# A change to a kernel

A Trainium2 kernel in Tile for eight cores. Each change is traced through the code before it is run; then its result is given, and at the end why.

## The inputs

From the reference program:

~~~python
kernel_name = 'mk_decoder_postln_d1_seqx_r2_dc2866'
~~~

The reference program's inputs, by name, type and shape, before any split over the cores:

~~~text
x: bfloat16 [16, 256, 512]
ctx_1024: bfloat16 [16, 256, 512]
L0_attn_norm_w: bfloat16 [512]
L0_attn_Wq: bfloat16 [512, 512]
L0_attn_Wk: bfloat16 [512, 512]
L0_attn_Wv: bfloat16 [512, 512]
L0_attn_Wbeta: bfloat16 [8, 512]
L0_attn_bbeta: bfloat16 [8]
L0_attn_Wig: bfloat16 [8, 512]
L0_attn_big: bfloat16 [8]
L0_attn_Wog: bfloat16 [8, 512]
L0_attn_bog: bfloat16 [8]
L0_attn_Wout: bfloat16 [512, 512]
L0_attn_bout: bfloat16 [512]
L0_ffn_gamma: bfloat16 [512]
L0_ffn_beta: bfloat16 [512]
L0_ffn_gate_w: bfloat16 [8, 512]
L0_ffn_w1: bfloat16 [8, 512, 2048]
L0_ffn_b1: bfloat16 [8, 2048]
L0_ffn_w2: bfloat16 [8, 2048, 512]
L0_ffn_b2: bfloat16 [8, 512]
~~~

## The kernel

This version passes the check below.

~~~python
import contextlib
import math
import ml_dtypes
import numpy as np
import concourse.bass as bass
import concourse.tile as tile
from concourse import mybir
from concourse.kernels.custom_comms.operand import get_peer_info
from concourse.libnrt import PhysicalAddress, logical_to_physical_core_id
F32 = mybir.dt.float32
BF = mybir.dt.bfloat16
ALU = mybir.AluOpType
ACT = mybir.ActivationFunctionType
ENG = mybir.EngineType
B, L, D, NH, DH = 16, 256, 512, 8, 64
FF = 2048
KT = D // 128
FT = FF // 128
EPS = 1e-5
def input_shard_spec():
    pair = ("core_b", "hbm")
    return {
        "L0_ffn_w1": (pair, None, None),
        "L0_ffn_b1": (pair, None),
        "L0_ffn_w2": (pair, None, None),
        "L0_ffn_b2": (pair, None),
    }
def _tables():
    bf = ml_dtypes.bfloat16
    half = DH // 2
    inv = 1.0 / 10000.0 ** (np.arange(half, dtype=np.float64) / half)
    ang = np.arange(L, dtype=np.float64)[None, :] * inv[:, None]
    c = np.cos(ang)
    s = np.sin(ang)
    cos = np.concatenate([c, c, c, c], 0)
    sin = np.concatenate([s, s, s, s], 0)
    i = np.arange(128)
    diff = i[None, :] - i[:, None]
    dec0 = np.where(diff >= 0, 0.9 ** np.maximum(diff, 0), 0.0)
    dec1 = 0.9 ** (diff + 128)
    tri = (diff >= 0).astype(np.float64)
    sel = np.zeros((128, 8))
    for q in range(128):
        if q % 32 < 24:
            sel[q, q % 8] = 1.0
    a = np.concatenate([np.eye(128), tri], 1).astype(bf)
    b = np.concatenate([cos, sin, sel, dec0, dec1], 1).astype(bf)
    return a, b
STAGED = [(1, 0, 1), (1, 0, 3), (1, 1, 1), (1, 1, 3)]
PIECES = ((0, 384), (384, 128))
LAST = 3
ORDER = """
wsq01=G wsq00=G nwT sq1=A xt01.0 xt00.0 xt03.0 xt02.0 xt01.1 xt00.1 xt03.1 xt02.1 nwE xe00=V warm0 xe01=A
xe03=V xt11.0 xt11.1 sq2=A xe02=V xt10.0 xt10.1 xt13.0 xt13.1 xe11=V xt12.0 xt12.1 qkq00m0 wgT bgM xe10=A
xe12=V sq0=A wsk01=G wsk00=V wgE bgE sq3=V qkq01m0 qkk00m0 z0 xe13=V lnms z1 rr qkq00m1 wsq10=A wsq11=G zs0
zs1 qkq01m1 rawq00=A zn qkk01m0 wsk11=G ez rawq01=V sp qkk00m1 wsk10=G ls xsq0=V cT xcq0=G F rawk00=A Bp
qkk01m1 Ap cE Aa Bc Ah v1 rawk01=A Ar Am c20=A Al xsk0=V atT xck0=G ve1=A v0 rq00=V atE rq01=V xb2=V ab00
ve0=A c23=V qkk10 xb3=V ex0010 xb1=G rk00=V ex0011 rk01=V qkk11 rawk10=V ex0000 xb0=G ab01 ex0001 rawk11=V S00
se001 ex0110 xck1=V qkq10 se000 ex0100 pr002=V xsk1=G ex0111 pr000=V qkq11 rawq10=A pr003=V pr001=V ex0101
ab10 rawq11=V rs0 ex1010 Y00 se011 xcq1=V ex1011 rk10=G v2 xsq1=V ex1000 ye00=V v3 rk11=G ex1001 rq10=V gs0=A
rq11=V ab11 se010 ve2=V ve3=A S01 se100 ex1110 pr012=V c21=G ex1111 pr010=V ex1100 S11 pr011=V se101 ex1101
pr013=V rs1 se111 sc113 Y01 gs1=A se110 pr112=V sc111 pr113=G ye01=V S10 lastexp pr110=V W1 c22=G pr102=V
sc103 pr111=V pr100=V sc101 pr103=G Y11 ms1 rs2 ye11=A pr101=V rs3 ma1 gs2=A u21 Y10 gs3=A e11 W0 ns1 ye10=A
na1 vx1 W2 pw1 ms0 xn1 ma0 x21=G u20 T10 T11 W3 te11=A te10=V x2b1=V ns0 f1.0 f1.1 e10 ge1.0 na0 f1.2 ms3
ge1.1 f1.3 ge1.2 f1.4 vx0 ge1.3 f1.5 ms2 ge1.4 f1.6 pw0 ge1.5 f1.7 ma3 ge1.6 f1.8 ma2 e13 ge1.7 f1.9 xn0 ge1.8
f1.10 e12 x20=G ge1.9 u22 f1.11 ge1.10 g1.0 ge1.11 g1.1 ns2 g1.2 x2b0=G f1.12 f1.13 u23 ge1.12 f1.14 ge1.13
f1.15 na2 ge1.14 T00 ns3 T01 ge1.15 g1.3 te00=A g1.4 vx2 g1.5 na3 pw2 g1.6 vx3 te01=A g1.7 g1.8 pw3 xn2 g1.9
g1.10 x22=V g1.11 xn3 x2b2=G g1.12 x23=V g1.13 g1.14 g1.15 f0.0 x2b3=G ad1 f0.1 ge0.0 f0.2 ge0.1 f0.3 os1
ge0.2 g0.0 ge0.3 g0.1 g0.2 oa1 g0.3 ov1 np1 f0.4 f0.5 ge0.4 f0.6 fin1 ge0.5 f0.7 ge0.6 g0.4 send1 ge0.7 f0.8
g0.5 ge0.8 g0.6 f0.9 f0.10 ge0.9 g0.7 ge0.10 f0.11 f0.12 ge0.11 f0.13 ge0.12 f0.14 ge0.13 f0.15 ge0.14 T20 T21
ge0.15 g0.8 te20=V te21=A g0.9 g0.10 g0.11 g0.12 g0.13 g0.14 g0.15 f2.0 ad0 f2.1 ge2.0 f2.2 ge2.1 f2.3 os0
ge2.2 g2.0 ge2.3 f2.4 g2.1 oa0 ge2.4 g2.2 ov0 g2.3 np0 g2.4 f2.5 fin0 f2.6 ge2.5 f2.7 send0 ge2.6 f2.8 ge2.7
f2.9 ge2.8 g2.5 ge2.9 g2.6 f2.10 f2.11 ge2.10 f2.12 ge2.11 f2.13 ge2.12 f2.14 ge2.13 f2.15 ge2.14 T30 T31
ge2.15 g2.7 te30=V te31=A g2.8 g2.9 g2.10 g2.11 g2.12 g2.13 g2.14 g2.15 f3.0 ad2 f3.1 ge3.0 f3.2 ge3.1 f3.3
os2 ge3.2 f3.4 ge3.3 f3.5 ge3.4 f3.6 oa2 ge3.5 f3.7 ov2 ge3.6 g3.0.0 np2 ge3.7 f3.8 fin2 g3.0.1 g3.1.0 ge3.8
g3.1.1 f3.9 send2 f3.10 ge3.9 f3.11 ge3.10 f3.12 ge3.11 f3.13 ge3.12 f3.14 ge3.13 f3.15 ge3.14 g3.2.0 g3.2.1
ge3.15 g3.3.0 g3.4.0 g3.5.0 g3.3.1 g3.4.1 g3.5.1 g3.6.0 g3.7.0 g3.8.0 g3.9.0 g3.10.0 g3.11.0 g3.12.0 g3.13.0
g3.14.0 g3.15.0 g3.6.1 g3.7.1 g3.8.1 os3.0 g3.9.1 g3.10.1 g3.11.1 g3.12.1 g3.13.1 g3.14.1 g3.15.1 os3.1 oa3
ov3 np3 fin3.0 fin3.1 send3
"""
def kernel(tc: tile.TileContext, ins: dict, outs: list) -> None:
    nc = tc.nc
    out = outs[0]
    ta_np, tb_np = _tables()
    ta_d = nc.inline_tensor(ta_np, name="tab_a")
    tb_d = nc.inline_tensor(tb_np, name="tab_b")
    with tc.sbuf_pool(name="keep", bufs=1) as keep, tc.sbuf_pool(name="wk", bufs=2) as wk, tc.sbuf_pool(
        name="sm", bufs=4
    ) as sm, tc.psum_pool(name="ps", bufs=8) as ps, tc.manual_schedule(
        engines={ENG.PE, ENG.Activation, ENG.DVE, ENG.Pool, ENG.SP}
    ):
        ops = {}
        live = {}
        def op(name):
            def put(fn):
                ops[name] = fn
                return fn
            return put
        def bank(shape=(128, 512), dt=F32, name="mm"):
            return ps.tile(list(shape), dt, name=name, tag="mm")
        def on():
            return live["on"]
        def vec():
            return nc.vector if on() == "V" else nc.gpsimd
        def copy(dst, src):
            if on() == "A":
                nc.scalar.activation(dst, src, ACT.Copy)
            else:
                vec().tensor_copy(dst, src)
        ta = keep.tile([128, ta_np.shape[1]], BF, name="ta")
        tb = keep.tile([128, tb_np.shape[1]], BF, name="tb")
        eye, tri = ta[:, 0:128], ta[:, 128:256]
        cos, sin, sel = tb[:, 0:256], tb[:, 256:512], tb[:, 512:520]
        dec0, dec1 = tb[:, 520:648], tb[:, 648:776]
        wall = keep.tile([128, 4, KT, D], BF, name="wall")
        wT = {nm: wall[:, n] for n, nm in enumerate(("Wq", "Wk", "Wv", "Wout"))}
        def load_w(nm, lo=0, n=D, queue=nc.sync):
            queue.dma_start_transpose(out=wT[nm][:, :, lo : lo + n], in_=ins["L0_attn_" + nm][lo : lo + n, :])
        x_sb = keep.tile([128, 4, D], BF, name="x_sb")
        ctx = keep.tile([128, 4, D], BF, name="ctx")
        pid = nc.sync.partition_id()
        def load_tok(dst, src, m, h0=0, n=2):
            v = src.rearrange("(m c) (h p) d -> c p m h d", c=8, p=128)
            nc.sync.dma_start(
                out=dst[:, 2 * m + h0 : 2 * m + h0 + n, :],
                in_=v[bass.ds(pid, 1), :, m, h0 : h0 + n].rearrange("a p h d -> p (a h) d"),
            )
        def row(name, src):
            t = keep.tile([128, D], BF, name=name)
            nc.sync.dma_start(out=t[:], in_=src.unsqueeze(0).broadcast_to([128, D]))
            return t
        rows = keep.tile([44, 128], BF, name="rows")
        wg = keep.tile([24, D], BF, name="wg")
        bgr = keep.tile([1, 24], BF, name="bgr")
        load_w("Wq", 0, 256, nc.scalar)
        for i, b in enumerate(("bbeta", "big", "bog")):
            nc.scalar.dma_start(out=bgr[:, 8 * i : 8 * i + 8], in_=ins["L0_attn_" + b][:].unsqueeze(0))
        nc.gpsimd.dma_start(out=rows[0:4, :], in_=ins["L0_attn_norm_w"][:].rearrange("(k p) -> k p", p=128))
        nc.gpsimd.dma_start(out=ta[:], in_=ta_d[:, :])
        for i, w in enumerate(("Wbeta", "Wig", "Wog")):
            nc.gpsimd.dma_start(out=wg[8 * i : 8 * i + 8, :], in_=ins["L0_attn_" + w][:, :])
        nc.gpsimd.dma_start(out=rows[4:8, :], in_=ins["L0_ffn_gamma"][:].rearrange("(k p) -> k p", p=128))
        nc.gpsimd.dma_start(out=rows[8:12, :], in_=ins["L0_ffn_beta"][:].rearrange("(k p) -> k p", p=128))
        nc.gpsimd.dma_start(out=rows[12:44, :], in_=ins["L0_ffn_b1"][:, :].rearrange("e (k p) -> (e k) p", p=128))
        load_tok(x_sb, ins["x"], 0, 0, 1)
        load_tok(x_sb, ins["x"], 0, 1, 1)
        load_tok(x_sb, ins["x"], 1)
        nc.scalar.preload_act_table_set("natural_log_exp_and_others")
        load_w("Wk", 0, 256)
        nc.sync.dma_start(out=tb[:], in_=tb_d[:, :])
        load_w("Wq", 256, 256)
        load_w("Wk", 256, 256)
        load_w("Wv")
        load_tok(ctx, ins["ctx_1024"], 0)
        load_tok(ctx, ins["ctx_1024"], 1)
        bout = row("bout", ins["L0_attn_bout"][:])
        load_w("Wout")
        b2 = [row(f"b2_{e}", ins["L0_ffn_b2"][e]) for e in range(2)]
        w1, w2 = [], []
        for e in range(2):
            w1.append(keep.tile([128, KT, FF], BF, name=f"w1_{e}"))
            w2.append(keep.tile([128, FT, D], BF, name=f"w2_{e}"))
            nc.sync.dma_start(out=w1[e][:], in_=ins["L0_ffn_w1"][e].rearrange("(k p) f -> p k f", p=128))
            for s in range(2):
                nc.sync.dma_start(
                    out=w2[e][:, 8 * s : 8 * s + 8, :],
                    in_=ins["L0_ffn_w2"][e, 1024 * s : 1024 * s + 1024, :].rearrange("(k p) f -> p k f", p=128),
                )
        idle = keep.tile([128, 512], BF, name="idle")
        nc.vector.memset(idle[:], 0.0)
        mhalf = keep.tile([128, 2], F32, name="mhalf")
        nc.vector.memset(mhalf[:], -0.5)
        eps6 = keep.tile([128, 1], F32, name="eps6")
        nc.vector.memset(eps6[:], 1e-6)
        eps5 = keep.tile([128, 1], F32, name="eps5")
        nc.vector.memset(eps5[:], EPS)
        one_r = keep.tile([1, 128], BF, name="one_r")
        nc.vector.memset(one_r[:], 1.0)
        onesf = keep.tile([128, 128], F32, name="onesf")
        nc.vector.memset(onesf[:], 1.0)
        a3 = keep.tile([128, 2, 2, 32], BF, name="a3")
        nc.vector.memset(a3[:], 0.0)
        trif = keep.tile([128, 128], F32, name="trif")
        nc.vector.tensor_copy(trif[:], tri)
        def warm(n):
            p = bank(name="warm")
            for _ in range(n):
                nc.tensor.matmul(p[:], idle[:, 0:128], idle[:], start=True, stop=True)
        for n in range(1):
            ops[f"warm{n}"] = lambda: warm(1)
        nw = keep.tile([128, 4], F32, name="nw")
        xT = keep.tile([128, KT, 512], BF, name="xT")
        ssq = keep.tile([128, 4], F32, name="ssq")
        wgT = keep.tile([128, KT, 24], BF, name="wgT")
        lnms = keep.tile([128, 4], F32, name="lnms")
        rr = keep.tile([128, 4], F32, name="rr")
        bg = keep.tile([128, 24], F32, name="bg")
        z, na_, ex, sp, ls = (keep.tile([128, 4, 24], F32, name=n) for n in ("z", "na", "ex", "sp", "ls"))
        Arow = keep.tile([128, 4, 8], F32, name="Arow")
        Bcol = keep.tile([128, 4, 8], F32, name="Bcol")
        rem = keep.tile([128, 2, 2, 8], F32, name="rem")
        at_sb = keep.tile([128, 2, 128], BF, name="at_sb")
        @op("nwT")
        def _():
            p = live["nw"] = bank((128, 8), BF, "nwp")
            nc.tensor.transpose(p[:, 0:4], rows[0:4, :], eye[0:4, 0:4])
        @op("nwE")
        def _():
            nc.vector.tensor_copy(nw[:], live.pop("nw")[:, 0:4])
        def x_block(m, k):
            def turned(h):
                @op(f"xt{m}{k}.{h}")
                def _():
                    if h == 0:
                        live["xt", m, k] = bank((128, 256), BF, "xtp")
                    nc.tensor.transpose(
                        live["xt", m, k][:, 128 * h : 128 * h + 128],
                        x_sb[:, 2 * m + h, 128 * k : 128 * k + 128],
                        eye,
                    )
            turned(0)
            turned(1)
            @op(f"xe{m}{k}")
            def _():
                p = live.pop(("xt", m, k))
                dst = xT[:, k, 256 * m : 256 * m + 256]
                if on() == "A":
                    nc.scalar.activation(dst, p[:], ACT.Copy, scale=nw[:, k : k + 1])
                else:
                    nc.vector.tensor_scalar(dst, p[:], nw[:, k : k + 1], None, ALU.mult)
        def x_square(t):
            @op(f"sq{t}")
            def _():
                junk = wk.tile([128, D], BF, name="junk" + on(), bufs=1)
                x, total = x_sb[:, t, :], ssq[:, t : t + 1]
                if on() == "A":
                    nc.scalar.activation(junk[:], x, ACT.Square, accum_out=total)
                else:
                    nc.vector.scalar_tensor_tensor(junk[:], x, 1.0, x, ALU.mult, ALU.mult, accum_out=total)
        for m in range(2):
            for k in range(KT):
                x_block(m, k)
        for t in range(4):
            x_square(t)
        @op("wgT")
        def _():
            gp = live["wg"] = bank((128, KT, 32), BF, "gp")
            for k in range(KT):
                nc.tensor.transpose(gp[:, k, 0:24], wg[:, 128 * k : 128 * k + 128], eye[0:24, 0:24])
        @op("wgE")
        def _():
            nc.vector.tensor_copy(wgT[:], live.pop("wg")[:, :, 0:24])
        @op("lnms")
        def _():
            nc.scalar.activation(lnms[:], ssq[:], ACT.Ln, bias=eps6[:], scale=1.0 / D)
        @op("rr")
        def _():
            nc.scalar.activation(rr[:], lnms[:], ACT.Exp, scale=-0.5)
        @op("bgM")
        def _():
            p = live["bg"] = bank((128, 24), F32, "bgp")
            nc.tensor.matmul(p[:], one_r[:], bgr[:], start=True, stop=True)
        @op("bgE")
        def _():
            nc.vector.tensor_copy(bg[:], live.pop("bg")[:])
        def gate_logits(m):
            @op(f"z{m}")
            def _():
                zp = live["z", m] = bank((128, 2, 24), F32, "zp")
                for h in range(2):
                    t = 2 * m + h
                    for k in range(KT):
                        nc.tensor.matmul(
                            zp[:, h, :],
                            xT[:, k, 128 * t : 128 * t + 128],
                            wgT[:, k, :],
                            start=(k == 0),
                            stop=(k == KT - 1),
                        )
            @op(f"zs{m}")
            def _():
                zp = live.pop(("z", m))
                for h in range(2):
                    t = 2 * m + h
                    nc.vector.scalar_tensor_tensor(z[:, t], zp[:, h, :], rr[:, t : t + 1], bg[:], ALU.mult, ALU.add)
        gate_logits(0)
        gate_logits(1)
        @op("zn")
        def _():
            nc.vector.scalar_tensor_tensor(na_[:], z[:], -1.0, z[:], ALU.mult, ALU.min)
        @op("ez")
        def _():
            nc.scalar.activation(ex[:], na_[:], ACT.Exp)
        @op("sp")
        def _():
            nc.scalar.activation(sp[:], ex[:], ACT.Ln, bias=1.0)
        @op("ls")
        def _():
            nc.vector.scalar_tensor_tensor(ls[:], z[:], 0.0, sp[:], ALU.min, ALU.subtract)
        @op("F")
        def _():
            lf = ls[:].rearrange("p (b h) g -> p b h g", b=2)[:, :, :, 0:8]
            fp = live["F"] = bank((128, 2, 2, 8), F32, "fp")
            nc.tensor.matmul(fp[:].rearrange("p b h g -> p (b h) g"), trif[:], ls[:, :, 0:8], start=True, stop=False)
            nc.tensor.matmul(fp[:, :, 1, :], onesf[:], lf[:, :, 0, :], start=False, stop=True)
        lnb = lnms[:].unsqueeze(2).broadcast_to([128, 4, 8])
        arv = Arow[:].rearrange("p (b h) g -> p h b g", b=2)
        hi, mid, lo = (a3[:, :, :, 8 * c : 8 * c + 8] for c in range(3))
        @op("Ap")
        def _():
            nc.vector.scalar_tensor_tensor(Arow[:], lnb, -0.5, ls[:, :, 16:24], ALU.mult, ALU.add)
        @op("Bp")
        def _():
            nc.vector.tensor_tensor(Bcol[:], ls[:, :, 8:16], lnb, ALU.subtract)
        @op("Aa")
        def _():
            fpv = live["F"][:].rearrange("p b h g -> p (b h) g")
            nc.vector.tensor_tensor(Arow[:], Arow[:], fpv, ALU.add)
        @op("Bc")
        def _():
            fpv = live.pop("F")[:].rearrange("p b h g -> p (b h) g")
            nc.vector.scalar_tensor_tensor(
                Bcol[:], Bcol[:], math.log(1.0 / math.sqrt(DH)), fpv, ALU.add, ALU.subtract
            )
        @op("Ah")
        def _():
            nc.vector.tensor_copy(hi, arv)
        @op("Ar")
        def _():
            nc.vector.tensor_tensor(rem[:], arv, hi, ALU.subtract)
        @op("Am")
        def _():
            nc.vector.tensor_copy(mid, rem[:])
        @op("Al")
        def _():
            nc.vector.tensor_tensor(lo, rem[:], mid, ALU.subtract)
        @op("atT")
        def _():
            atp = live["at"] = bank((128, 2, 128), BF, "atp")
            for h in range(2):
                for r in range(2):
                    nc.tensor.transpose(atp[64 * r : 64 * r + 64, h, :], a3[:, h].rearrange("p b c -> p (b c)"), eye)
        @op("atE")
        def _():
            nc.vector.tensor_copy(at_sb[:], live.pop("at")[:])
        rqk = [keep.tile([128, 2, 2, 512], BF, name=f"rqk{g}", tag=f"far{2 + g}") for g in range(2)]
        roped = {(nm, g): rqk[g][:, n] for g in range(2) for n, nm in enumerate("qk")}
        v = keep.tile([128, 4, D], BF, name="v")
        wP = [keep.tile([128, 2, 2, KT, 128], BF, name=f"wP{g}", tag=f"far{g}") for g in range(2)]
        def qk(nm, g):
            n = "qk".index(nm)
            def half(c):
                @op(f"ws{nm}{g}{c}")
                def _():
                    w = wT["W" + nm][:, :, 256 * g : 256 * g + 256].rearrange("p k (h c d) -> p c k h d", c=2, d=32)
                    copy(wP[g][:, n, c].rearrange("p k (h d) -> p k h d", d=32), w[:, c])
                def product(tag, lo, size):
                    @op(f"qk{nm}{g}{c}{tag}")
                    def _():
                        if lo == 0:
                            if c == 0:
                                live["raw", nm, g] = wk.tile([128, 2, 512], BF, name="raw")
                            live["qk", nm, g, c] = bank(name="qk")
                        p = live["qk", nm, g, c]
                        for k in range(KT):
                            nc.tensor.matmul(
                                p[:, lo : lo + size],
                                wP[g][:, n, c, k, :],
                                xT[:, k, lo : lo + size],
                                start=(k == 0),
                                stop=(k == KT - 1),
                            )
                if g == 0:
                    product("m0", 0, 256)
                    product("m1", 256, 256)
                else:
                    product("", 0, 512)
                @op(f"raw{nm}{g}{c}")
                def _():
                    copy(live["raw", nm, g][:, c, :], live.pop(("qk", nm, g, c))[:])
                @op(f"r{nm}{g}{c}")
                def _():
                    xs, xc = live["xs", nm, g], live["xc", nm, g]
                    vec().tensor_tensor(
                        roped[nm, g][:, c, :], xc[:, c, :], xs[:, 1 - c, :], ALU.add if c else ALU.subtract
                    )
            half(0)
            half(1)
            def times(key, table):
                @op(f"{key}{nm}{g}")
                def _():
                    x = live[key, nm, g] = wk.tile([128, 2, 512], BF, name=key)
                    vec().tensor_tensor(
                        x[:].rearrange("p c (b t) -> p (c b) t", b=2),
                        live["raw", nm, g][:].rearrange("p c (b t) -> p (c b) t", b=2),
                        table.unsqueeze(1).broadcast_to([128, 4, 256]),
                        ALU.mult,
                    )
            times("xs", sin)
            times("xc", cos)
        for g in range(2):
            for nm in "qk":
                qk(nm, g)
        def vproj(t):
            @op(f"v{t}")
            def _():
                p = live["v", t] = bank(name="v")
                for k in range(KT):
                    nc.tensor.matmul(
                        p[:], xT[:, k, 128 * t : 128 * t + 128], wT["Wv"][:, k, :], start=(k == 0), stop=(k == KT - 1)
                    )
            @op(f"ve{t}")
            def _():
                copy(v[:, t, :], live.pop(("v", t))[:])
        dec = [[keep.tile([128, 4, 3, 128], BF, name=f"dec{bi}{g}", tag=f"near{2 * bi + g}") for g in range(2)] for bi in range(2)]
        def decay(bi, g):
            @op(f"ab{bi}{g}")
            def _():
                ab = [bank(name="ab") for _ in range(2)]
                for n in range(2):
                    for r in range(2):
                        lo = 64 * r + 32 * bi
                        h = 4 * g + 2 * r + n
                        nc.tensor.matmul(
                            ab[r][:, 256 * n : 256 * n + 256],
                            sel[lo : lo + 24, h : h + 1].broadcast_to([24, 128]),
                            at_sb[lo : lo + 24].rearrange("p h t -> p (h t)"),
                            start=True,
                            stop=True,
                        )
                live["ab", bi, g, 0], live["ab", bi, g, 1] = ab
            def expo(r, n):
                @op(f"ex{bi}{g}{r}{n}")
                def _():
                    ab = live["ab", bi, g, r]
                    h, i = 4 * g + 2 * r + n, 2 * r + n
                    nc.scalar.activation(
                        dec[bi][g][:, i, 0:2, :].rearrange("p a b -> p (a b)"),
                        ab[:, 256 * n : 256 * n + 256],
                        ACT.Exp,
                        bias=Bcol[:, 2 * bi, h : h + 1],
                    )
                    nc.scalar.activation(
                        dec[bi][g][:, i, 2, :],
                        ab[:, 256 * n + 128 : 256 * n + 256],
                        ACT.Exp,
                        bias=Bcol[:, 2 * bi + 1, h : h + 1],
                    )
            def select(r):
                @op(f"se{bi}{g}{r}")
                def _():
                    nc.gpsimd.affine_select(
                        out=dec[bi][g][:, 2 * r : 2 * r + 2, 0:3:2, :],
                        in_=dec[bi][g][:, 2 * r : 2 * r + 2, 0:3:2, :],
                        pattern=[[0, 2], [0, 2], [1, 128]],
                        compare_op=ALU.is_ge,
                        fill=0.0,
                        base=0,
                        channel_multiplier=-1,
                    )
            for r in range(2):
                expo(r, 0)
                expo(r, 1)
                select(r)
        yT = [keep.tile([128, KT, 256], BF, name=f"yT{bi}") for bi in range(2)]
        def attention(bi, g):
            t0 = 256 * bi
            @op(f"S{bi}{g}")
            def _():
                live["pr", bi, g] = wk.tile([128, 4, 384], BF, name="pr")
                s = live["S", bi, g] = [bank((128, 384), F32, "s") for _ in range(4)]
                for (o, n, ks, qs) in ((0, 256, t0, t0), (256, 128, t0 + 128, t0 + 128)):
                    for c in range(2):
                        for h in range(4):
                            lo = 32 * h
                            nc.tensor.matmul(
                                s[h][:, o : o + n],
                                roped["k", g][lo : lo + 32, c, ks : ks + 128],
                                roped["q", g][lo : lo + 32, c, qs : qs + n],
                                start=(c == 0),
                                stop=(c == 1),
                                skip_group_check=True,
                            )
            def product(h):
                if (bi, g, h) in STAGED:
                    @op(f"sc{bi}{g}{h}")
                    def _():
                        live["sc", bi, g, h] = wk.tile([128, 384], BF, name="sc")
                        nc.scalar.activation(live["sc", bi, g, h][:], live["S", bi, g][h][:], ACT.Copy)
                @op(f"pr{bi}{g}{h}")
                def _():
                    vec().tensor_tensor(
                        live["pr", bi, g][:, h, :],
                        (live["sc", bi, g, h] if (bi, g, h) in STAGED else live["S", bi, g][h])[:],
                        dec[bi][g][:, h].rearrange("p a b -> p (a b)"),
                        ALU.mult,
                    )
            for h in range(4):
                product(h)
            @op(f"Y{bi}{g}")
            def _():
                pr = live.pop(("pr", bi, g))
                live.pop(("S", bi, g))
                yp = live["Y", bi, g] = bank((128, 2, 256), F32, "yp")
                for i in range(2):
                    for hf, o, n in ((0, 0, 256), (1, 128, 128)):
                        for u in range(2):
                            h = 4 * g + 2 * i + u
                            nc.tensor.matmul(
                                yp[64 * u : 64 * u + 64, i, o : o + n],
                                v[:, 2 * bi + hf, 64 * h : 64 * h + 64],
                                pr[:, 2 * i + u, 256 * hf : 256 * hf + n],
                                start=(hf == 0),
                                stop=(hf == 1),
                                skip_group_check=True,
                            )
            @op(f"ye{bi}{g}")
            def _():
                copy(yT[bi][:, 2 * g : 2 * g + 2, :], live.pop(("Y", bi, g))[:])
        for bi in range(2):
            for g in range(2):
                decay(bi, g)
                attention(bi, g)
        cols = keep.tile([128, 44], F32, name="cols")
        gam, bet, b1 = cols[:, 4:8], cols[:, 8:12], [cols[:, 12:28], cols[:, 28:44]]
        @op("cT")
        def _():
            p = live["cols"] = bank((128, 64), BF, "cp")
            nc.tensor.transpose(p[:, 0:44], rows[:], eye[0:44, 0:44])
        @op("cE")
        def _():
            nc.vector.tensor_copy(cols[:], live.pop("cols")[:, 0:44])
        xb, c2 = x_sb, ctx
        gs = keep.tile([128, 4, D], BF, name="gs")
        xnT = keep.tile([128, 4, KT, 128], BF, name="xnT")
        x2b = keep.tile([128, 4, D], BF, name="x2b")
        def stats(name, key, source):
            @op(f"{name}s{key}")
            def _():
                s6 = live[name + "6", key] = sm.tile([128, 6], F32, name="s6" + name)
                nc.vector.bn_stats(s6[:], source())
            @op(f"{name}a{key}")
            def _():
                mv = live[name, key] = sm.tile([128, 2], F32, name="mv" + name)
                nc.vector.bn_aggr(mv[:], live.pop((name + "6", key))[:])
        def norms(t):
            bi, hf = t // 2, t % 2
            @op(f"c2{t}")
            def _():
                if on() == "A":
                    nc.scalar.activation(c2[:, t, :], ctx[:, t, :], ACT.Square)
                else:
                    vec().tensor_tensor(c2[:, t, :], ctx[:, t, :], ctx[:, t, :], ALU.mult)
            @op(f"xb{t}")
            def _():
                vec().tensor_tensor(xb[:, t, :], x_sb[:, t, :], bout[:], ALU.add)
            @op(f"rs{t}")
            def _():
                p = live["rs", t] = bank(name="rs")
                if hf:
                    nc.tensor.matmul(p[:], dec1, c2[:, t - 1, :], start=True, stop=False)
                nc.tensor.matmul(p[:], dec0, c2[:, t, :], start=(hf == 0), stop=True)
            @op(f"gs{t}")
            def _():
                p = live.pop(("rs", t))
                if on() == "A":
                    nc.scalar.activation(gs[:, t, :], p[:], ACT.Identity, bias=1.0)
                else:
                    nc.vector.tensor_scalar(gs[:, t, :], p[:], 1.0, None, ALU.add)
            @op(f"W{t}")
            def _():
                p = live["W", t] = bank(name="u1")
                nc.tensor.matmul(p[:], eye, xb[:, t, :], start=True, stop=False)
                for i in range(KT):
                    nc.tensor.matmul(
                        p[:],
                        yT[bi][:, i, 128 * hf : 128 * hf + 128],
                        wT["Wout"][:, i, :],
                        start=False,
                        stop=(i == KT - 1),
                    )
            stats("m", t, lambda: live["W", t][:])
            @op(f"e1{t}")
            def _():
                e1 = live["e1", t] = sm.tile([128, 2], F32, name="e1")
                nc.vector.tensor_scalar(e1[:, 0:1], live["m", t][:, 1:2], EPS, EPS * EPS, ALU.mult, ALU.add)
                nc.vector.tensor_scalar(e1[:, 1:2], live["m", t][:, 1:2], EPS**2, EPS**3, ALU.mult, ALU.add)
            @op(f"u2{t}")
            def _():
                u2 = live["u2", t] = wk.tile([128, D], BF, name="u2")
                nc.vector.scalar_tensor_tensor(
                    u2[:], live.pop(("W", t))[:], live["m", t][:, 0:1], gs[:, t, :], ALU.subtract, ALU.mult
                )
            stats("n", t, lambda: live["u2", t][:])
            @op(f"vx{t}")
            def _():
                n, e1 = live["n", t], live.pop(("e1", t))
                ve = live["ve", t] = sm.tile([128, 2], F32, name="ve2")
                nc.vector.tensor_scalar(ve[:, 1:2], n[:, 1:2], 1.0 + EPS, e1[:, 1:2], ALU.mult, ALU.add)
                nc.vector.tensor_scalar(ve[:, 0:1], n[:, 1:2], e1[:, 0:1], 0.25, ALU.add, ALU.mult)
            @op(f"pw{t}")
            def _():
                r = live["r", t] = sm.tile([128, 2], F32, name="r2")
                nc.gpsimd.tensor_tensor(r[:], live.pop(("ve", t))[:], mhalf[:], ALU.pow)
            @op(f"xn{t}")
            def _():
                xn = live["xn", t] = wk.tile([128, D], BF, name="xn", bufs=3)
                r, m2 = live["r", t], live["n", t]
                nc.vector.tensor_scalar(xn[:], live["u2", t][:], m2[:, 0:1], r[:, 1:2], ALU.subtract, ALU.mult)
            @op(f"x2{t}")
            def _():
                x2 = live["x2", t] = wk.tile([128, D], BF, name="x2")
                r, m2, u2 = live["r", t], live["n", t], live["u2", t]
                vec().tensor_scalar(x2[:], u2[:], m2[:, 0:1], r[:, 0:1], ALU.subtract, ALU.mult)
            @op(f"x2b{t}")
            def _():
                vec().tensor_tensor(x2b[:, t, :], live.pop(("x2", t))[:], b2[hf][:], ALU.add)
            def turn(half):
                @op(f"T{t}{half}")
                def _():
                    xp = live["T", t, half] = bank((128, 2, 128), BF, "xnp")
                    for c in range(2):
                        k = 2 * half + c
                        nc.tensor.transpose(xp[:, c, :], live["xn", t][:, 128 * k : 128 * k + 128], eye)
                @op(f"te{t}{half}")
                def _():
                    xp = live.pop(("T", t, half))
                    for c in range(2):
                        k = 2 * half + c
                        if on() == "A":
                            nc.scalar.activation(
                                xnT[:, t, k, :],
                                xp[:, c, :],
                                ACT.Identity,
                                bias=bet[:, k : k + 1],
                                scale=gam[:, k : k + 1],
                            )
                        else:
                            nc.vector.tensor_scalar(
                                xnT[:, t, k, :], xp[:, c, :], gam[:, k : k + 1], bet[:, k : k + 1], ALU.mult, ALU.add
                            )
            turn(0)
            turn(1)
        for t in range(4):
            vproj(t)
            norms(t)
        @op("lastexp")
        def _():
            nc.scalar.preload_act_table_set("gelu_and_others")
        def ffn(t):
            e = t % 2
            split = 2 if t == LAST else 0
            def chunk(f):
                @op(f"f{t}.{f}")
                def _():
                    if f == 0:
                        live["hT", t] = wk.tile([128, FT, 128], BF, name="hT")
                    p = live["h", t, f] = bank((128, 128), F32, "h")
                    for k in range(KT):
                        nc.tensor.matmul(
                            p[:],
                            w1[e][:, k, 128 * f : 128 * f + 128],
                            xnT[:, t, k, :],
                            start=(k == 0),
                            stop=(k == KT - 1),
                        )
                @op(f"ge{t}.{f}")
                def _():
                    nc.scalar.activation(
                        live["hT", t][:, f, :], live.pop(("h", t, f))[:], ACT.Gelu, bias=b1[e][:, f : f + 1]
                    )
                def down(c, lo, n):
                    @op(f"g{t}.{f}.{c}" if split else f"g{t}.{f}")
                    def _():
                        if f == 0:
                            live["u3", t, c] = bank((128, n), F32, "u3")
                            if split:
                                nc.tensor.matmul(
                                    live["u3", t, c][:], eye, x2b[:, t, lo : lo + n], start=True, stop=False
                                )
                        nc.tensor.matmul(
                            live["u3", t, c][:],
                            live["hT", t][:, f, :],
                            w2[e][:, f, lo : lo + n],
                            start=(f == 0 and not split),
                            stop=(f == FT - 1),
                        )
                for c, (lo, n) in enumerate(PIECES if split else [(0, D)]):
                    down(c, lo, n)
            for f in range(FT):
                chunk(f)
            if split:
                s6 = sm.tile([128, split, 6], F32, name="s6last", bufs=1)
                def part(c):
                    @op(f"os{t}.{c}")
                    def _():
                        nc.vector.bn_stats(s6[:, c, :], live["u3", t, c][:])
                for c in range(split):
                    part(c)
                @op(f"oa{t}")
                def _():
                    mv = live["o", t] = sm.tile([128, 2], F32, name="mvo")
                    nc.vector.bn_aggr(mv[:], s6[:])
            else:
                @op(f"ad{t}")
                def _():
                    u = live["sum", t] = wk.tile([128, D], F32, name="u4", tag="xs")
                    nc.vector.tensor_tensor(u[:], live.pop(("u3", t, 0))[:], x2b[:, t, :], ALU.add)
                stats("o", t, lambda: live["sum", t][:])
            if split:
                @op(f"ov{t}")
                def _():
                    nc.scalar.preload_act_table_set("natural_log_exp_and_others")
                    ve = live["ve4", t] = sm.tile([128, 1], F32, name="ve4")
                    nc.scalar.activation(ve[:], live["o", t][:, 1:2], ACT.Ln, bias=eps5[:])
                @op(f"np{t}")
                def _():
                    r4 = live["r4", t] = sm.tile([128, 1], F32, name="r4")
                    nc.scalar.activation(r4[:], live.pop(("ve4", t))[:], ACT.Exp, scale=-0.5)
            else:
                @op(f"ov{t}")
                def _():
                    ve = live["ve4", t] = sm.tile([128, 1], F32, name="ve4")
                    nc.vector.tensor_scalar(ve[:], live["o", t][:, 1:2], EPS, None, ALU.add)
                @op(f"np{t}")
                def _():
                    r4 = live["r4", t] = sm.tile([128, 1], F32, name="r4")
                    nc.gpsimd.tensor_tensor(r4[:], live.pop(("ve4", t))[:], mhalf[:, 0:1], ALU.pow)
            def finish(c, name):
                @op(name)
                def _():
                    if c == 0:
                        live["fin", t] = keep.tile([128, D], BF, name=f"fin{t}")
                    if split:
                        cuts = [[(0, 0, 256, 0)], [(0, 256, 128, 256), (1, 0, 128, 384)]][c]
                        cuts = [(live["u3", t, p][:, lo : lo + n], lo0, n) for p, lo, n, lo0 in cuts]
                    else:
                        cuts = [(live["sum", t][:], 0, D)]
                    for src, lo, n in cuts:
                        nc.vector.tensor_scalar(
                            live["fin", t][:, lo : lo + n],
                            src,
                            live["o", t][:, 0:1],
                            live["r4", t][:],
                            ALU.subtract,
                            ALU.mult,
                        )
            if split:
                for c in range(split):
                    finish(c, f"fin{t}.{c}")
                ops[f"send{t}"] = lambda: send(t, [((3, 5), 0, D // 2), ((4, 6), D // 2, D)])
            else:
                finish(0, f"fin{t}")
                ops[f"send{t}"] = lambda: send(t, [((t - (t > LAST), t - (t > LAST)), 0, D)])
        for t in range(4):
            ffn(t)
        outv = out.rearrange("(bi a s) (hf p) d -> bi a hf p s d", bi=2, a=2, p=128)
        near, far = [], []
        opened = contextlib.ExitStack()
        def send(t, parts):
            if not near:
                near.extend(keep.tile([128, 3, D], BF, name=f"gn{u}", tag=f"near{u}") for u in range(4))
                far.extend(keep.tile([128, 4, D], BF, name=f"gf{u}", tag=f"far{u}") for u in range(4))
                live["cc"] = opened.enter_context(
                    tc.collective(replica_groups=[list(range(8))], shared_outs=[g[:] for g in near + far], sems=7)
                )
            cc = live["cc"]
            fin = live["fin", t]
            for arm in tc.SwitchCoreId([ENG.Pool, ENG.SP], n=128):
                rank = arm.logical % 8
                if rank:
                    root = PhysicalAddress.from_phys(
                        logical_to_physical_core_id(arm.logical - rank, arm.node_id_4), node_id=arm.node_id_4
                    )
                    peer = get_peer_info(arm.pa, root)
                    for s, lo, hi in parts:
                        cc.remote_dma(
                            near[t][:, rank - 1, lo:hi] if rank < 4 else far[t][:, rank - 4, lo:hi],
                            fin[:, lo:hi],
                            remote_sem=cc.sems[s[rank // 4]],
                            pid=peer.peer_pid,
                            routing_id=peer.peer_routing_id,
                            dma_engine_mask=peer.peer_dma_mask,
                        )
                    continue
                inc = [0, 0]
                for r in range(1, 8):
                    src = PhysicalAddress.from_phys(
                        logical_to_physical_core_id(arm.logical + r, arm.node_id_4), node_id=arm.node_id_4
                    )
                    inc[r // 4] += get_peer_info(src, arm.pa).peer_dma_mask.bit_count()
                cc.wait_entry_barrier(synchronizes=[near[t][:], far[t][:]])
                bi, hf = t // 2, t % 2
                o = outv[bi, :, hf]
                for s, lo, hi in parts:
                    nc.sync.dma_start(out=o[0, :, 0, lo:hi], in_=fin[:, lo:hi])
                for s, lo, hi in parts:
                    one = s[0] == s[1]
                    cc.wait_inc(
                        cc.sems[s[0]],
                        inc[0] + inc[1] * one,
                        acquire=[near[t][:, :, lo:hi]] + [far[t][:, :, lo:hi]] * one,
                    )
                    nc.sync.dma_start(out=o[0, :, 1:4, lo:hi], in_=near[t][:, :, lo:hi])
                    if not one:
                        cc.wait_inc(cc.sems[s[1]], inc[1], acquire=[far[t][:, :, lo:hi]])
                    nc.sync.dma_start(out=o[1, :, :, lo:hi], in_=far[t][:, :, lo:hi])
        warm(7)
        with opened:
            for item in ORDER.split():
                name, _, live["on"] = item.partition("=")
                ops.pop(name)()
        assert not ops
~~~

## The check

Each version is built for the chip and then run in the instruction-level simulator with its race detector on. The run must end, and the outputs must be finite and agree with the reference within bounds. A version can fail by a data race, a semaphore race, a deadlock, NaN or inf, wrong values, a read of memory that it has not written, or a refusal by the build. The simulator fills memory that was never written with NaN and refuses most reads of bytes that still belong to an earlier tile. Tile gives a tile its slot at its first write; tiles of one tag take their slots in the order in which the code first writes them, while other ready work may be reordered; a deadlock over slots is found when the kernel is built. The race detector takes semaphore waits and drains, with what follows from them, as order. Queue order serves between TensorE's matmuls and transposes, except in the row-tile case below; on another engine it does not order a compute instruction's write after an earlier compute instruction's read, whatever the distance. It also counts as data races, when nothing orders them, two engines on one PSUM bank and 32-partition quadrant, reads included; two matmuls from different row tiles of one tiling mode into one bank and quadrant; and two Pool instructions in which different Q7 cores both read or both write the same 16 partitions, the cores being counted from each operand's start partition. A wait on an engine's compute instruction covers its earlier compute instructions. Most reads of SBUF or PSUM bytes last written under another tensor's name are refused, padding included.

## Change 1, to the kernel above

~~~diff
--- before.py
+++ after.py
@@ -58,7 +58,7 @@
 ve0=A c23=V qkk10 xb3=V ex0010 xb1=G rk00=V ex0011 rk01=V qkk11 rawk10=V ex0000 xb0=G ab01 ex0001 rawk11=V S00
 se001 ex0110 xck1=V qkq10 se000 ex0100 pr002=V xsk1=G ex0111 pr000=V qkq11 rawq10=A pr003=V pr001=V ex0101
 ab10 rawq11=V rs0 ex1010 Y00 se011 xcq1=V ex1011 rk10=G v2 xsq1=V ex1000 ye00=V v3 rk11=G ex1001 rq10=V gs0=A
-rq11=V ab11 se010 ve2=V ve3=A S01 se100 ex1110 pr012=V c21=G ex1111 pr010=V ex1100 S11 pr011=V se101 ex1101
+ve2=A rq11=V ab11 se010 S01 se100 ex1110 pr012=V c21=G ex1111 pr010=V ex1100 S11 pr011=V se101 ex1101 ve3=A
 pr013=V rs1 se111 sc113 Y01 gs1=A se110 pr112=V sc111 pr113=G ye01=V S10 lastexp pr110=V W1 c22=G pr102=V
 sc103 pr111=V pr100=V sc101 pr103=G Y11 ms1 rs2 ye11=A pr101=V rs3 ma1 gs2=A u21 Y10 gs3=A e11 W0 ns1 ye10=A
 na1 vx1 W2 pw1 ms0 xn1 ma0 x21=G u20 T10 T11 W3 te11=A te10=V x2b1=V ns0 f1.0 f1.1 e10 ge1.0 na0 f1.2 ms3
~~~

### Trace

1. Hunk, one ORDER line.
   - `ve2` moves from after `se010` to before `rq11=V`, and its engine changes from V to A.
   - `ve3=A` moves from before `S01` to the end of the line, after `ex1101`.
   - Touched: PSUM tag "mm" (8 slots), the life of the `v2` and `v3` banks, and `v[:, 2, :]` and `v[:, 3, :]`. No shape, semaphore or index changes, and each name still occurs once, so `ops.pop(name)()` and `assert not ops` hold.

2. Engine legality of `ve2=A`. `copy` takes `nc.scalar.activation(dst, src, ACT.Copy)`, reading a fp32 [128,512] PSUM bank and writing bf16 SBUF. ScalarE reads PSUM at any dtype, and narrow dtypes are restricted only for writes into PSUM (Trainium skill, PSUM page). The output is SBUF. Copy is filler in every table set (ScalarE page), so the set active before `lastexp` serves. Legal.

3. Who reads `v`? `Y{bi}{g}` reads `v[:, 2*bi+hf, ...]`. `Y00` and `Y01` read blocks 0 and 1. `Y11` and `Y10` read blocks 2 and 3, and both stand on later lines than the new `ve3`. So both blocks are written, under the name `v`, before their first read in program order. Tile draws the ACT-to-PE waits from those accesses. Closed by `pr101=V ... Y11` order: `Y11` follows `ve3`.

4. Does holding the `v3` bank longer exhaust 8 slots? Counting live "mm" tiles in code order, each released after its last reader:
   - Before `ab00`, `v1` is released by `ve1` and `at` by `atE`; `v0` plus `ab00` gives 3.
   - `ve0` 2; `qkk10` 3; `ex0010 ex0011` free `ab00[1]`, 2; `qkk11` 3; `rawk10` 2; `ab01` 4; `ex0001` 3; `rawk11` 2; `S00` 6; `qkq10` 7.
   - `pr002` 6; `ex0111` 5; `pr000` 4; `qkq11` 5; `rawq10` 4; `pr003 pr001` 2; `ex0101` 1, leaving `qkq11`.
   - `ab10` 3; `rawq11` 2; `rs0` 3; `Y00` 4; `ex1011` 3; `v2` 4; `ye00` 3; `v3` 4; `ex1001` 3; `gs0` 2, leaving `v2` and `v3`.

5. From there in the new order:
   - `ve2=A` 1 (`v3`); `ab11` 3; `S01` 7.
   - `pr012` 6; `ex1111` frees `ab11[1]`, 5; `pr010` 4, leaving `v3`, `ab11[0]`, `S01[1]`, `S01[3]`.
   - `S11` takes 4 more: 8 live.
   - `pr011` 7; `ex1101` 6; `ve3` 5; `pr013` 4.
   The peak is exactly 8, against `bufs=8`. The old order had 7 here. It fits, with no spare bank.

6. Is the count of `ab11` right? `ex{bi}{g}{r}{n}` reads `live["ab", bi, g, r]`, so `ex1110`/`ex1111` read bank r=1 and `ex1100`/`ex1101` read r=0. One bank is free before `S11`, as counted. Nothing allocates between `S01` and `S11`, because `c21=G` has no bank.

7. Can the wait for those slots close a cycle? `S11` on PE waits for `pr012`, `pr010` (DVE) and `ex1111` (ACT).
   - ACT runs `gs0`, `ve2`, `ex1110`, `ex1111`, `ex1100`, `ex1101`, `ve3`. `ve2` needs only `v2`, and `gs0` only `rs0`, both earlier on PE.
   - The products need `S01`, exponentials issued earlier, and `se011`/`se010`, all earlier in code.
   - Even if a slot of `S11` were the one held by `v3`, `ve3` needs `v3` and `ex1101`, which need `ab11`; none of these waits on `S11`. No cycle.

8. PSUM collisions: the `v3` bank is read by ACT while PE fills `S01` and `S11`. Two live tiles own separate banks, since [128,512] fp32 is a full 2 KiB bank. A reused bank waits on its previous reader. ACT reading `v3` while DVE reads `S01[3]` touches different banks. Closed.

9. Neighbours: on DVE `rq11` now follows `rq10` without `ve2` between them. It reads `xc` and `xs` and writes `roped["q",1][:, 1]`, disjoint from `v`, with the semaphores supplied by Tile. After `ve3` the live set is the old one, so `rs1`, `Y01` and `S10` meet unchanged pressure: `S10` starts with `S11[0]` alone live and reaches 5.

10. Weighing: no fault was found. The riskiest point is `S11` at eight live banks; it is closed by `pr012=V`, `ex1111` and `pr010=V` standing before `S11`, freeing three banks beside the one left over. The values are the same copies on another engine. The forecast is a pass.

Verdict before the run: it passes the check (chance of passing: 92 in 100).

### Result

The version passed the check.

## Why change 1 passed

A near version read memory that it had not written, or went out of bounds:

~~~text
concourse.bass_interp.WorkerFailure: Worker process crashed during simulation: 1 (exit code 1), 2 (exit code 1), 3 (exit code 1), 4 (exit code 1), 5 (exit code 1), 6 (exit code 1), 7 (exit code 1), 8 (exit code 1)
Worker 1 raised RuntimeError: Attempt to read data for sbuf tensor rqk1_191 (id: 46) accessed memory that's uninitialized
(The other workers' errors are in this exception's `raised`, and on stderr.)
~~~

From that version to this one:

~~~diff
--- before.py
+++ after.py
@@ -58,6 +58,6 @@
 ve0=A c23=V qkk10 xb3=V ex0010 xb1=G rk00=V ex0011 rk01=V qkk11 rawk10=V ex0000 xb0=G ab01 ex0001 rawk11=V S00
 se001 ex0110 xck1=V qkq10 se000 ex0100 pr002=V xsk1=G ex0111 pr000=V qkq11 rawq10=A pr003=V pr001=V ex0101
-ab10 rawq11=V rs0 ex1010 Y00 se011 xcq1=V ex1011 rk10=G v2 xsq1=V rq10=V rq11=V ye00=V ex1000 S01 v3 rk11=G
-ex1001 gs0=A ve2=A ab11 se010 se100 ex1110 pr012=V c21=G ex1111 pr010=V ex1100 S11 pr011=V se101 ex1101 ve3=A
+ab10 rawq11=V rs0 ex1010 Y00 se011 xcq1=V ex1011 rk10=G v2 xsq1=V ex1000 ye00=V v3 rk11=G ex1001 rq10=V gs0=A
+ve2=A rq11=V ab11 se010 S01 se100 ex1110 pr012=V c21=G ex1111 pr010=V ex1100 S11 pr011=V se101 ex1101 ve3=A
 pr013=V rs1 se111 sc113 Y01 gs1=A se110 pr112=V sc111 pr113=G ye01=V S10 lastexp pr110=V W1 c22=G pr102=V
 sc103 pr111=V pr100=V sc101 pr103=G Y11 ms1 rs2 ye11=A pr101=V rs3 ma1 gs2=A u21 Y10 gs3=A e11 W0 ns1 ye10=A
~~~

Two places could break. `ve3=A` now stands after `S11`, so the bank of `v3` lives longer. Before `S11` four "mm" banks are held: `v3`, one of `ab11`, and two of `S01`. With four more, `S11` makes 8, which `bufs=8` just allows; `ve3` needs only `v3` and a turn on ACT, so nothing waits in a circle. `Y11` and `Y10` read `v` blocks 2 and 3 on later lines than `ve3`.

The second place is the position of `S01`. It reads `roped["k", 1]` and `roped["q", 1]` for both values of `c`, all in `rqk1`. In the passing order `rk10`, `rk11`, `rq10` and `rq11` precede it. The near version has `rq11=V ye00=V ex1000 S01 v3 rk11=G`: the emission loop issues the score matmuls before `rk11` writes the `c=1` half of k. Tile derives waits from accesses already traced, so no wait on a later writer exists. The message names `rqk1_191` as uninitialized; it does not name the reader, but only `S01` and `S11` read `rqk1`, and of these only `S01` stands before one of its writers, `rk11`. The deciding rule, from the code and the message, is that a writer must be issued before its reader. This change leaves `S01` after `rk11=G` and `rq11=V`. A chip would read stale bytes there; not run.

The trace in hindsight. The forecast was right. Steps 4 and 5 decided it: the recount gives 7 banks at `S01`, 4 before `S11`, 8 with it, as written, and the result settles that the full pool builds. Step 9 is false where it says "`rq11` now follows `rq10` without `ve2` between them" as a change: in the old order `ve2=V` came after `rq11=V` and `se010`, so DVE lost an instruction between `rq11` and `pr012`, not before `rq11`. That affects nothing. Step 3 is also false where it cites "`pr101=V ... Y11` order": `pr101=V` stands after `Y11` on that line; its conclusion holds, because `Y11` does follow `ve3`. No step checked that `rk11` and `rq11` precede `S01`; the near version breaks this for `rk11`, and the printed ORDER keeps it for both. No step rested on left-out lines.

To carry over. When tokens of a hand-written issue list move, check for each reader that every writer of the values it takes comes earlier in the list, and recount the live banks at the fullest point.
